# A change to a kernel

A Trainium2 kernel in raw Bass. Each change is traced through the code before it is run; then its result is given, and at the end why.

## The inputs

The reference program's inputs, by name, type and shape:

~~~text
dense_ctx: float32 [512, 16]
ids: int32 [512, 39]
tbl_0: float32 [125000, 16]
tbl_1: float32 [1000, 16]
tbl_2: float32 [1250, 16]
tbl_3: float32 [12500, 16]
tbl_4: float32 [1250, 16]
tbl_5: float32 [1000, 16]
tbl_6: float32 [125000, 16]
tbl_7: float32 [1250, 16]
tbl_8: float32 [1000, 16]
tbl_9: float32 [1000, 16]
tbl_10: float32 [1000, 16]
tbl_11: float32 [12500, 16]
tbl_12: float32 [125000, 16]
tbl_13: float32 [12500, 16]
tbl_14: float32 [1250, 16]
tbl_15: float32 [125000, 16]
tbl_16: float32 [12500, 16]
tbl_17: float32 [1250, 16]
tbl_18: float32 [1250, 16]
tbl_19: float32 [125000, 16]
tbl_20: float32 [1250, 16]
tbl_21: float32 [1250, 16]
tbl_22: float32 [12500, 16]
tbl_23: float32 [1000, 16]
tbl_24: float32 [12500, 16]
tbl_25: float32 [125000, 16]
tbl_26: float32 [1250, 16]
tbl_27: float32 [125000, 16]
tbl_28: float32 [12500, 16]
tbl_29: float32 [125000, 16]
tbl_30: float32 [125000, 16]
tbl_31: float32 [1250, 16]
tbl_32: float32 [1000, 16]
tbl_33: float32 [125000, 16]
tbl_34: float32 [1000, 16]
tbl_35: float32 [125000, 16]
tbl_36: float32 [12500, 16]
tbl_37: float32 [1250, 16]
tbl_38: float32 [12500, 16]
W_top1: float32 [272, 512]
b_top1: float32 [512]
W_top2: float32 [512, 256]
b_top2: float32 [256]
W_top3: float32 [256, 1]
L0_rec_W0: float32 [1521, 128]
L0_rec_W1: float32 [4992, 128]
~~~

## The kernel

This version passes the check below.

~~~python
from contextlib import ExitStack
import concourse.bass as bass
import concourse.mybir as mybir
import numpy as np
F = 39
D = 16
B = 512
O = 128
P = 128
TILES = B // P
SHIFTS = (F + 1) // 2
PER = 3
R = PER * F
PT = -(-SHIFTS // PER)
ROWS = [min(PER, SHIFTS - PER * t) * F for t in range(PT)]
CH = 512
CB = CH // D
CPT = P // CB
CHUNKS = TILES * CPT
SUBS = CH // P
SB = P // D
GW = F + 1
UPC = -(-PT // 2)
UNITS = CHUNKS * UPC
UPT = CPT * UPC
LAG = 2
GOFF = UPC + LAG + 1
GROUPS = [(0, 13), (13, 26), (26, F)]
SPLIT_AT = [4, 9, 12]
X_AT = UPT - 2
S2_STEPS = 12
HID1, HID2, DC = 512, 256, 16
H1T, H2T = HID1 // P, HID2 // P
XJ = 2
PREP = XJ + 2 * CPT
def unit_tiles(p):
    return [t for t in (2 * p, 2 * p + 1) if t < PT]
def build(nc, ids, tables, dense_t, w0_pair, w0_mirror, w1, wt1, bt1, wt2, bt2, wt3, select, ident16, ident32, out):
    f32, bf16, f32r, i32 = mybir.dt.float32, mybir.dt.bfloat16, mybir.dt.float32r, mybir.dt.int32
    ACT, ALU = mybir.ActivationFunctionType, mybir.AluOpType
    ctx = ExitStack()
    with ctx:
        def sb(name, shape, dt=f32):
            return ctx.enter_context(nc.sbuf_tensor(name, shape, dt))
        def bank(name):
            return ctx.enter_context(nc.psum_tensor(name, [P, 512], f32))
        def sem(name):
            return ctx.enter_context(nc.semaphore(name))
        ids_sb = sb("ids_sb", [P, TILES, F], i32)
        emb = sb("emb", [P, TILES, F * D])
        parts = sb("parts", [P, 3, F * D], bf16)
        xs = sb("xs", [R, 2, P, D], bf16)
        xa = sb("xa", [R, 2, P, D])
        sel = sb("sel", [R, PT + 1, R], bf16)
        id16 = sb("id16", [P, P], bf16)
        id32 = sb("id32", [P, P])
        z = sb("z", [R, 2, 2, CH])
        z_hi = sb("z_hi", [R, 3, 2, CH], f32r)
        z_lo = sb("z_lo", [R, 3, 2, CH], f32r)
        w0p = sb("w0p", [R, PT, O])
        w0m = sb("w0m", [R, PT, O])
        w0_hi = sb("w0_hi", [R, PT, O], f32r)
        w0_lo = sb("w0_lo", [R, PT, O], f32r)
        xi = sb("xi", [O, CH])
        xit_hi = sb("xit_hi", [P, 2, CH], f32r)
        xit_lo = sb("xit_lo", [P, 2, CH], f32r)
        xt = sb("xt", [P, 2, 2, SUBS, GW], f32r)
        diag = sb("diag", [P, 2, 2, SUBS, SB, GW], f32r)
        g = sb("g", [O, 2, GW, P])
        w1_sb = sb("w1_sb", [O, F, O])
        z1 = sb("z1", [O, B])
        z2 = sb("z2", [O, B])
        dt_sb = sb("dt_sb", [DC, B])
        wt1_sb = sb("wt1_sb", [P, 2, HID1])
        wt1c_sb = sb("wt1c_sb", [DC, HID1])
        wt2_sb = sb("wt2_sb", [P, H1T, HID2])
        wt3_sb = sb("wt3_sb", [P, H2T])
        bt1_sb = sb("bt1_sb", [P, H1T])
        bt2_sb = sb("bt2_sb", [P, H2T])
        hidden = g[:, 0, :, :].rearrange("p m b -> p (m b)")
        h1 = hidden[:, 0:H1T * B].rearrange("p (k b) -> p k b", b=B)
        h2 = hidden[:, H1T * B:(H1T + H2T) * B].rearrange("p (k b) -> p k b", b=B)
        y_sb = sb("y_sb", [1, B])
        b_bank = [bank(f"b_bank{j}") for j in range(3)]
        l1_bank = bank("l1_bank")
        xit_bank = bank("xit_bank")
        prep_bank = bank("prep_bank")
        g_bank = bank("g_bank")
        s2_bank = bank("s2_bank")
        prep16 = prep_bank[:, :].bitcast(bf16)
        ids_in = sem("ids_in")
        consts_in = sem("consts_in")
        w0_in = sem("w0_in")
        w1_in = sem("w1_in")
        mlp_in = sem("mlp_in")
        gathered = [[sem(f"gathered{bt}_{k}") for k in range(len(GROUPS))] for bt in range(TILES)]
        hi_cast = sem("hi_cast")
        rest1 = sem("rest1")
        mid_cast = sem("mid_cast")
        lo_cast = sem("lo_cast")
        prep_filled = sem("prep_filled")
        prep_taken = sem("prep_taken")
        xt_hi_done = sem("xt_hi_done")
        w0_summed = sem("w0_summed")
        w0_split = sem("w0_split")
        zeroed = sem("zeroed")
        selected = sem("selected")
        product = sem("product")
        rounded = sem("rounded")
        remainder = sem("remainder")
        l1_used = sem("l1_used")
        xi_copied = sem("xi_copied")
        xi_turned = sem("xi_turned")
        xit_hi_done = sem("xit_hi_done")
        xit_lo_done = sem("xit_lo_done")
        diag_in = [sem(f"diag_in{j}") for j in range(2)]
        g_summed = sem("g_summed")
        g_copied = sem("g_copied")
        s2_done = sem("s2_done")
        z_copied = sem("z_copied")
        mlp_mm = sem("mlp_mm")
        mlp_act = sem("mlp_act")
        y_copied = sem("y_copied")
        y_out = sem("y_out")
        block = ctx.enter_context(nc.Block())
        def x_job(bt, k):
            return PREP * bt + k
        def a_job(bt, c):
            return PREP * bt + XJ + 2 * c
        def xt_job(bt, c):
            return PREP * bt + XJ + 1 + 2 * c
        def q_of(u, j=0):
            return u // UPC * PT + 2 * (u % UPC) + j
        GATE = [0, 3 * P, B]
        MLP_MM = H1T + H2T + 1
        @block.gpsimd
        def _(pool):
            pool.wait_ge(ids_in, 16)
            for bt in range(TILES):
                for k, (lo, hi) in enumerate(GROUPS):
                    for f in range(lo, hi):
                        nc.gpsimd.indirect_dma_start(
                            emb[:, bt, f * D:(f + 1) * D], None, tables[f],
                            bass.IndirectOffsetOnAxis(ids_sb[:, bt, f:f + 1], 0)).then_inc(gathered[bt][k], 16)
        @block.sync
        def _(sp):
            sp.dma_start(ids_sb[:], ids).then_inc(ids_in, 16)
            sp.dma_start(w0p[:], w0_pair.rearrange("t p o -> p t o")).then_inc(w0_in, 16)
            sp.dma_start(w0m[:], w0_mirror.rearrange("t p o -> p t o")).then_inc(w0_in, 16)
            sp.dma_start(sel[:], select).then_inc(consts_in, 16)
            sp.dma_start(id16[:], ident16).then_inc(consts_in, 16)
            sp.dma_start(id32[:], ident32).then_inc(consts_in, 16)
            sp.dma_start(w1_sb[:], w1.rearrange("(m n) o -> n m o", n=O)).then_inc(w1_in, 16)
            sp.dma_start(wt1_sb[:], wt1[0:2 * P, :].rearrange("(k p) h -> p k h", p=P)).then_inc(mlp_in, 16)
            sp.dma_start(wt1c_sb[:], wt1[2 * P:2 * P + DC, :]).then_inc(mlp_in, 16)
            sp.dma_start(wt2_sb[:], wt2.rearrange("(k p) h -> p k h", p=P)).then_inc(mlp_in, 16)
            sp.dma_start(wt3_sb[:], wt3).then_inc(mlp_in, 16)
            sp.dma_start(bt1_sb[:], bt1).then_inc(mlp_in, 16)
            sp.dma_start(bt2_sb[:], bt2).then_inc(mlp_in, 16)
            sp.dma_start(dt_sb[:], dense_t).then_inc(mlp_in, 16)
            sp.wait_ge(zeroed, 3)
            for i in range(CHUNKS):
                sp.wait_ge(prep_taken, xt_job(i // CPT, i % CPT) + 1)
                if i >= 2:
                    sp.wait_ge(g_summed, SUBS * (i - 1))
                for b in range(SB):
                    sp.dma_start(diag[b * D:(b + 1) * D, i % 2, :, :, b, :].bitcast(f32),
                                 xt[b * D:(b + 1) * D, i % 2, :, :, :].bitcast(f32)).then_inc(diag_in[i % 2], 16)
            sp.wait_ge(y_copied, 2)
            sp.dma_start(out.rearrange("b o -> o b"), y_sb[:]).then_inc(y_out, 16)
            sp.wait_ge(y_out, 16)
        @block.scalar
        def _(act):
            def cast_hi(bt, k):
                lo, hi = (x * D for x in GROUPS[k])
                act.wait_ge(gathered[bt][k], 16 * (GROUPS[k][1] - GROUPS[k][0]))
                if bt:
                    act.wait_ge(prep_filled, x_job(bt - 1, XJ - 1) + 1)
                nc.scalar.activation(parts[:, 0, lo:hi], emb[:, bt, lo:hi], ACT.Copy).then_inc(hi_cast, 1)
            def cast_mid(bt, k):
                lo, hi = (x * D for x in GROUPS[k])
                act.wait_ge(rest1, len(GROUPS) * bt + k + 1)
                nc.scalar.activation(parts[:, 1, lo:hi], emb[:, bt, lo:hi], ACT.Copy).then_inc(mid_cast, 1)
            def take_x(bt, k):
                act.wait_ge(prep_filled, x_job(bt, k) + 1)
                nc.scalar.activation(
                    xs[:, bt % 2, :, k * D // XJ:(k + 1) * D // XJ],
                    prep16[0:R, :].rearrange("p (d b) -> p b d", b=P),
                    ACT.Copy).then_inc(prep_taken, 1)
            def take_a(bt, c):
                act.wait_ge(prep_filled, a_job(bt, c) + 1)
                nc.scalar.activation(xa[:, bt % 2, c * CB:(c + 1) * CB, :],
                                     prep_bank[0:R, :].rearrange("p (b d) -> p b d", d=D),
                                     ACT.Copy).then_inc(prep_taken, 1)
            def take_xt(bt, c):
                i = bt * CPT + c
                act.wait_ge(prep_filled, xt_job(bt, c) + 1)
                if i >= 2:
                    act.wait_ge(diag_in[i % 2], 16 * SB * (i // 2))
                nc.scalar.activation(xt[:, i % 2, 0, :, 0:F],
                                     prep_bank[:, 0:SUBS * GW].rearrange("p (s m) -> p s m", m=GW)[:, :, 0:F],
                                     ACT.Copy).then_inc(xt_hi_done, 1)
            for k in range(len(GROUPS)):
                cast_hi(0, k)
                cast_mid(0, k)
            for k in range(XJ):
                take_x(0, k)
            take_a(0, 0)
            for s in range(UNITS + GOFF):
                bt, v = divmod(s, UPT)
                if s < UNITS:
                    n = len(unit_tiles(s % UPC))
                    rows = ROWS[unit_tiles(s % UPC)[0]]
                    act.wait_ge(product, q_of(s, n))
                    if s >= 3:
                        act.wait_ge(l1_used, s - 2)
                    nc.scalar.activation(z_hi[0:rows, s % 3, 0:n, :], z[0:rows, s % 2, 0:n, :],
                                         ACT.Copy).then_inc(rounded, 1)
                j = s - GOFF
                if j >= 0:
                    gt = j // (CPT * SUBS)
                    act.wait_ge(g_summed, j + 1)
                    if gt >= 2 and j % (CPT * SUBS) == 0:
                        act.wait_ge(s2_done, gt - 1)
                        act.wait_ge(z_copied, 2 * (gt - 1))
                    b0 = j % (CPT * SUBS) * SB
                    nc.scalar.activation(g[:, gt % 2, :, b0:b0 + SB],
                                         g_bank[:, 0:SB * GW].rearrange("p (b m) -> p m b", m=GW),
                                         ACT.Copy).then_inc(g_copied, 1)
                if s >= UPC + LAG - 1 and (s - UPC - LAG + 1) % UPC == 0 and (s - UPC - LAG + 1) // UPC < CHUNKS:
                    i = (s - UPC - LAG + 1) // UPC
                    act.wait_ge(l1_used, UPC * (i + 1))
                    if i:
                        act.wait_ge(xi_turned, i)
                    nc.scalar.activation(xi[:], l1_bank[:], ACT.Copy).then_inc(xi_copied, 1)
                if s >= UPC + LAG and (s - UPC - LAG) % UPC == 0 and (s - UPC - LAG) // UPC < CHUNKS:
                    i = (s - UPC - LAG) // UPC
                    act.wait_ge(xi_turned, i + 1)
                    if i >= 2:
                        act.wait_ge(g_summed, SUBS * (i - 1))
                    nc.scalar.activation(xit_hi[:, i % 2, :], xit_bank[:], ACT.Copy).then_inc(xit_hi_done, 1)
                if bt < TILES:
                    if v % UPC == 1:
                        take_xt(bt, v // UPC)
                    if v % UPC == 2 and v // UPC < CPT - 1:
                        take_a(bt, v // UPC + 1)
                if bt + 1 < TILES:
                    for k, at in enumerate(SPLIT_AT):
                        if v == at:
                            cast_hi(bt + 1, k)
                        if v == at + 1:
                            cast_mid(bt + 1, k)
                    if v in (X_AT, X_AT + 1):
                        take_x(bt + 1, v - X_AT)
                    if v == X_AT + 1:
                        take_a(bt + 1, 0)
                if s == UNITS + GOFF - 1:
                    act.wait_ge(mlp_in, 16 * 7)
            def relus(m, w, first, n, bias):
                lo, hi = GATE[m:m + 2]
                for k in range(n):
                    act.wait_ge(mlp_mm, MLP_MM * m + first + k + 1)
                    nc.scalar.activation(w[:, k, lo:hi], b_bank[(first + k) % 3][:, 0:hi - lo], ACT.Relu,
                                         bias=bias[:, k:k + 1]).then_inc(mlp_act, 1)
            for m in range(2):
                relus(m, h1, 0, H1T, bt1_sb)
                relus(m, h2, H1T, H2T, bt2_sb)
        @block.vector
        def _(dve):
            def rest_hi(bt, k):
                lo, hi = (x * D for x in GROUPS[k])
                dve.wait_ge(hi_cast, len(GROUPS) * bt + k + 1)
                nc.vector.tensor_sub(emb[:, bt, lo:hi], emb[:, bt, lo:hi], parts[:, 0, lo:hi]).then_inc(rest1, 1)
            def rest_mid(bt, k):
                lo, hi = (x * D for x in GROUPS[k])
                dve.wait_ge(mid_cast, len(GROUPS) * bt + k + 1)
                if bt:
                    dve.wait_ge(prep_filled, x_job(bt - 1, XJ - 1) + 1)
                nc.vector.tensor_sub(parts[:, 2, lo:hi], emb[:, bt, lo:hi], parts[:, 1, lo:hi]).then_inc(lo_cast, 1)
            nc.vector.memset(diag[:].bitcast(f32), 0.0).then_inc(zeroed, 1)
            nc.vector.memset(xt[:, :, 0, :, F:GW].bitcast(f32), 1.0).then_inc(zeroed, 1)
            nc.vector.memset(xt[:, :, 1, :, F:GW].bitcast(f32), 0.0).then_inc(zeroed, 1)
            dve.wait_ge(w0_in, 32)
            nc.vector.tensor_add(w0p[:], w0p[:], w0m[:]).then_inc(w0_summed, 1)
            dve.wait_ge(w0_summed, 1)
            nc.vector.tensor_copy(w0_hi[:], w0p[:]).then_inc(w0_summed, 1)
            dve.wait_ge(w0_summed, 2)
            nc.vector.tensor_sub(w0_lo[:], w0p[:], w0_hi[:].bitcast(f32)).then_inc(w0_split, 1)
            for k in range(len(GROUPS)):
                rest_hi(0, k)
                rest_mid(0, k)
            def low(u):
                n = len(unit_tiles(u % UPC))
                rows = ROWS[unit_tiles(u % UPC)[0]]
                dve.wait_ge(rounded, u + 1)
                if u >= 3:
                    dve.wait_ge(l1_used, u - 2)
                nc.vector.tensor_sub(z_lo[0:rows, u % 3, 0:n, :], z[0:rows, u % 2, 0:n, :],
                                     z_hi[0:rows, u % 3, 0:n, :].bitcast(f32)).then_inc(remainder, 1)
            for s in range(UNITS + GOFF):
                bt, v = divmod(s, UPT)
                if s < UNITS:
                    c = v // UPC
                    if s >= 2:
                        dve.wait_ge(remainder, s - 1)
                        dve.wait_ge(rounded, s - 1)
                    if s % UPC == 0:
                        dve.wait_ge(prep_taken, a_job(bt, c) + 1)
                    for j, t in enumerate(unit_tiles(s % UPC)):
                        q = q_of(s, j)
                        dve.wait_ge(selected, q + 1)
                        nc.vector.tensor_tensor(
                            z[0:ROWS[t], s % 2, j, :],
                            xa[0:ROWS[t], bt % 2, c * CB:(c + 1) * CB, :].rearrange("p b d -> p (b d)"),
                            b_bank[q % 3][0:ROWS[t], :], ALU.mult).then_inc(product, 1)
                if 1 <= s <= UNITS:
                    low(s - 1)
                if s >= UPC + LAG and (s - UPC - LAG) % UPC == 0 and (s - UPC - LAG) // UPC < CHUNKS:
                    i = (s - UPC - LAG) // UPC
                    dve.wait_ge(xit_hi_done, i + 1)
                    if i >= 2:
                        dve.wait_ge(g_summed, SUBS * (i - 1))
                    nc.vector.tensor_sub(xit_lo[:, i % 2, :], xit_bank[:],
                                         xit_hi[:, i % 2, :].bitcast(f32)).then_inc(xit_lo_done, 1)
                if bt < TILES and v % UPC == 1:
                    i = bt * CPT + v // UPC
                    dve.wait_ge(xt_hi_done, i + 1)
                    if i >= 2:
                        dve.wait_ge(diag_in[i % 2], 16 * SB * (i // 2))
                    nc.vector.tensor_sub(xt[:, i % 2, 1, :, 0:F],
                                         prep_bank[:, 0:SUBS * GW].rearrange("p (s m) -> p s m", m=GW)[:, :, 0:F],
                                         xt[:, i % 2, 0, :, 0:F].bitcast(f32)).then_inc(prep_taken, 1)
                if bt + 1 < TILES:
                    for k, at in enumerate(SPLIT_AT):
                        if v == at:
                            rest_hi(bt + 1, k)
                        if v == at + 1:
                            rest_mid(bt + 1, k)
                done = (s - GOFF - UPT - S2_STEPS + 1)
                if done >= 0 and done % UPT == 0 and done // UPT < TILES - 1:
                    copy_z(nc, dve, done // UPT, g, z1, z2, s2_bank, g_copied, s2_done, z_copied)
            copy_z(nc, dve, TILES - 1, g, z1, z2, s2_bank, g_copied, s2_done, z_copied)
            for m in range(2):
                lo, hi = GATE[m:m + 2]
                dve.wait_ge(mlp_mm, MLP_MM * (m + 1))
                nc.vector.tensor_copy(y_sb[:, lo:hi], l1_bank[0:1, lo:hi]).then_inc(y_copied, 1)
        @block.tensor
        def _(pe):
            def turn_x(bt, k):
                if bt or k:
                    pe.wait_ge(prep_taken, x_job(bt, k))
                if k == 0:
                    pe.wait_ge(lo_cast, len(GROUPS) * (bt + 1))
                for j in range(D // XJ):
                    last = nc.tensor.transpose(prep16[0:R, j * P:(j + 1) * P],
                                               parts[:, :, :].rearrange("p k (m d) -> p (k m) d", d=D)[:, :, k * D // XJ + j],
                                               id16[:])
                last.then_inc(prep_filled, 1)
            def columns(bt, c):
                return xs[:, bt % 2, c * CB:(c + 1) * CB, :].rearrange("p b d -> p (b d)")
            def fill_a(bt, c):
                pe.wait_ge(prep_taken, a_job(bt, c))
                nc.tensor.matmul(prep_bank[0:R, :], sel[:, PT, :], columns(bt, c),
                                 start=True, stop=True).then_inc(prep_filled, 1)
            def turn_a(bt, c):
                pe.wait_ge(prep_taken, xt_job(bt, c))
                for r in range(SUBS):
                    b0 = c * CB + r * SB
                    last = nc.tensor.transpose(prep_bank[:, r * GW:(r + 1) * GW],
                                               xa[0:GW, bt % 2, b0:b0 + SB, :].rearrange("p b d -> p (b d)"),
                                               id32[0:GW, 0:GW])
                last.then_inc(prep_filled, 1)
            def layer1(u):
                i, p = divmod(u, UPC)
                pe.wait_ge(remainder, u + 1)
                if p == 0 and i:
                    pe.wait_ge(xi_copied, i)
                for j, t in enumerate(unit_tiles(p)):
                    k = ROWS[t]
                    first, final = t == 0, t == PT - 1
                    nc.tensor.matmul(l1_bank[:], w0_hi[0:k, t, :], z_hi[0:k, u % 3, j, :], start=first, stop=False)
                    nc.tensor.matmul(l1_bank[:], w0_hi[0:k, t, :], z_lo[0:k, u % 3, j, :], start=False, stop=False)
                    last = nc.tensor.matmul(l1_bank[:], w0_lo[0:k, t, :], z_hi[0:k, u % 3, j, :],
                                            start=False, stop=final)
                last.then_inc(l1_used, 1)
            def turn_xi(i):
                pe.wait_ge(xi_copied, i + 1)
                if i:
                    pe.wait_ge(xit_lo_done, i)
                for r in range(SUBS):
                    last = nc.tensor.transpose(xit_bank[:, r * P:(r + 1) * P], xi[:, r * P:(r + 1) * P], id32[:])
                last.then_inc(xi_turned, 1)
            def g_block(j):
                i, r = divmod(j, SUBS)
                if r == 0:
                    pe.wait_ge(xit_lo_done, i + 1)
                    pe.wait_ge(diag_in[i % 2], 16 * SB * (i // 2 + 1))
                if j:
                    pe.wait_ge(g_copied, j)
                x_hi, x_lo = (diag[:, i % 2, h, r, :, :].rearrange("p b m -> p (b m)") for h in range(2))
                y_hi, y_lo = (w[:, i % 2, r * P:(r + 1) * P] for w in (xit_hi, xit_lo))
                o = g_bank[:, 0:SB * GW]
                nc.tensor.matmul(o, y_hi, x_hi, start=True, stop=False)
                nc.tensor.matmul(o, y_hi, x_lo, start=False, stop=False)
                nc.tensor.matmul(o, y_lo, x_hi, start=False, stop=True).then_inc(g_summed, 1)
            def layer2(bt, first, end):
                if first == 0:
                    pe.wait_ge(g_copied, CPT * SUBS * (bt + 1))
                    if bt:
                        pe.wait_ge(z_copied, 2 * bt)
                for m in range(first, end):
                    last = nc.tensor.matmul(s2_bank[:, 0:P], w1_sb[:, m, :], g[:, bt % 2, m, :],
                                            start=m == 0, stop=m == F - 1)
                if end == F:
                    last.then_inc(s2_done, 1)
            def mlp1(m, k):
                lo, hi = GATE[m:m + 2]
                used = (H1T + H2T) * m + k
                if used >= 3:
                    pe.wait_ge(mlp_act, used - 2)
                o = b_bank[k % 3][:, 0:hi - lo]
                h = slice(k * P, (k + 1) * P)
                nc.tensor.matmul(o, wt1c_sb[:, h], dt_sb[:, lo:hi], start=True, stop=False)
                nc.tensor.matmul(o, wt1_sb[:, 0, h], z1[:, lo:hi], start=False, stop=False)
                nc.tensor.matmul(o, wt1_sb[:, 1, h], z2[:, lo:hi], start=False, stop=True).then_inc(mlp_mm, 1)
            def mlp2(m):
                lo, hi = GATE[m:m + 2]
                pe.wait_ge(mlp_act, (H1T + H2T) * m + H1T)
                for k in range(H2T):
                    for kk in range(H1T):
                        last = nc.tensor.matmul(b_bank[(H1T + k) % 3][:, 0:hi - lo], wt2_sb[:, kk, k * P:(k + 1) * P],
                                                h1[:, kk, lo:hi], start=kk == 0, stop=kk == H1T - 1)
                    last.then_inc(mlp_mm, 1)
            def mlp3(m):
                lo, hi = GATE[m:m + 2]
                pe.wait_ge(mlp_act, (H1T + H2T) * (m + 1))
                if m:
                    pe.wait_ge(y_copied, 1)
                for k in range(H2T):
                    last = nc.tensor.matmul(l1_bank[0:1, lo:hi], wt3_sb[:, k:k + 1], h2[:, k, lo:hi],
                                            start=k == 0, stop=k == H2T - 1)
                last.then_inc(mlp_mm, 1)
            pe.wait_ge(consts_in, 48)
            for k in range(XJ):
                turn_x(0, k)
            fill_a(0, 0)
            pe.wait_ge(w0_split, 1)
            pe.wait_ge(w1_in, 16)
            share = [F * k // S2_STEPS for k in range(S2_STEPS + 1)]
            for s in range(UNITS + GOFF):
                bt, v = divmod(s, UPT)
                if s < UNITS:
                    for j, t in enumerate(unit_tiles(s % UPC)):
                        q = q_of(s, j)
                        if q >= 3:
                            pe.wait_ge(product, q - 2)
                        nc.tensor.matmul(b_bank[q % 3][0:ROWS[t], :], sel[:, t, 0:ROWS[t]], columns(bt, v // UPC),
                                         start=True, stop=True).then_inc(selected, 1)
                if s == UNITS:
                    pe.wait_ge(mlp_in, 16 * 7)
                if LAG <= s < UNITS + LAG:
                    layer1(s - LAG)
                if s >= UPC + LAG and (s - UPC - LAG) % UPC == 0 and (s - UPC - LAG) // UPC < CHUNKS:
                    turn_xi((s - UPC - LAG) // UPC)
                if s >= GOFF:
                    g_block(s - GOFF)
                tile, k = divmod(s - GOFF - UPT, UPT)
                if tile >= 0 and k < S2_STEPS:
                    layer2(tile, share[k], share[k + 1])
                if bt < TILES:
                    if v % UPC == 1:
                        turn_a(bt, v // UPC)
                    if v % UPC == 2 and v // UPC < CPT - 1:
                        fill_a(bt, v // UPC + 1)
                if bt + 1 < TILES:
                    if v in (X_AT, X_AT + 1):
                        turn_x(bt + 1, v - X_AT)
                    if v == X_AT + 1:
                        fill_a(bt + 1, 0)
            pe.wait_ge(z_copied, 2 * (TILES - 1))
            for k in range(H1T):
                mlp1(0, k)
            layer2(TILES - 1, 0, F)
            mlp2(0)
            mlp3(0)
            pe.wait_ge(z_copied, 2 * TILES)
            for k in range(H1T):
                mlp1(1, k)
            mlp2(1)
            mlp3(1)
def copy_z(nc, dve, bt, g, z1, z2, s2_bank, g_copied, s2_done, z_copied):
    cols = slice(bt * P, (bt + 1) * P)
    dve.wait_ge(g_copied, CPT * SUBS * (bt + 1))
    nc.vector.tensor_copy(z1[:, cols], g[:, bt % 2, F, :]).then_inc(z_copied, 1)
    dve.wait_ge(s2_done, bt + 1)
    nc.vector.tensor_copy(z2[:, cols], s2_bank[:, 0:P]).then_inc(z_copied, 1)
def _pair_rows():
    n = np.arange(F)
    pair = np.zeros((PT, R), np.int64)
    mirror = np.full((PT, R), -1, np.int64)
    for k in range(SHIFTS):
        t, j = divmod(k, PER)
        m = (n + k) % F
        pair[t, j * F:(j + 1) * F] = n * F + m
        if k:
            mirror[t, j * F:(j + 1) * F] = m * F + n
    return pair, mirror
def _selections():
    s = np.zeros((R, PT + 1, R), np.float32)
    for t in range(PT + 1):
        for j in range(PER):
            for n in range(F):
                m = n if t == PT else (n + PER * t + j) % F
                s[m::F, t, j * F + n] = 1.0
    return s
def kernel(**inputs):
    import concourse.bacc as bacc
    import ml_dtypes
    from concourse.bass_utils import run_bass_kernel_spmd
    a = {k: np.asarray(v) for k, v in inputs.items()}
    pair, mirror = _pair_rows()
    w0 = a["L0_rec_W0"]
    w0_pair = np.zeros((PT, R, O), w0.dtype)
    w0_mirror = np.zeros((PT, R, O), w0.dtype)
    for t in range(PT):
        w0_pair[t, :ROWS[t]] = w0[pair[t, :ROWS[t]]]
        has = mirror[t] >= 0
        w0_mirror[t, has] = w0[mirror[t][has]]
    arrays = {
        "ids": np.ascontiguousarray(a["ids"].reshape(TILES, P, F).transpose(1, 0, 2)),
        "dense_t": np.ascontiguousarray(a["dense_ctx"].T),
        "w0_pair": w0_pair,
        "w0_mirror": w0_mirror,
        "w1": a["L0_rec_W1"],
        "wt1": a["W_top1"],
        "bt1": np.ascontiguousarray(a["b_top1"].reshape(H1T, P).T),
        "wt2": a["W_top2"],
        "bt2": np.ascontiguousarray(a["b_top2"].reshape(H2T, P).T),
        "wt3": np.ascontiguousarray(a["W_top3"].reshape(H2T, P).T),
        "select": _selections().astype(ml_dtypes.bfloat16),
        "ident16": np.eye(P, dtype=ml_dtypes.bfloat16),
        "ident32": np.eye(P, dtype=np.float32),
    }
    arrays.update({f"tbl_{f}": a[f"tbl_{f}"] for f in range(F)})
    nc = bacc.Bacc("TRN2", target_bir_lowering=False, num_devices=1)
    aps = {k: nc.dram_tensor(k, v.shape, mybir.dt.from_np(v.dtype), kind="ExternalInput").ap()
           for k, v in arrays.items()}
    tables = [aps.pop(f"tbl_{f}") for f in range(F)]
    out = nc.dram_tensor("y", (B, 1), mybir.dt.float32, kind="ExternalOutput").ap()
    build(nc, tables=tables, out=out, **aps)
    return run_bass_kernel_spmd(nc, [arrays], core_ids=[0]).results[0]["y"]
~~~

## The check

Each version is built for the chip and then run in the instruction-level simulator with its race detector on. The run must end, and the outputs must be finite and agree with the reference within bounds. A version can fail by a data race, a semaphore race, a deadlock, NaN or inf, wrong values, a read of memory that it has not written, or a refusal by the build. The simulator fills memory that was never written with NaN and refuses most reads of bytes that still belong to an earlier tile.

## Change 1, to the kernel above

~~~diff
--- before.py
+++ after.py
@@ -20,21 +20,27 @@
 SUBS = CH // P
 SB = P // D
 GW = F + 1
-UPC = -(-PT // 2)
-UNITS = CHUNKS * UPC
-UPT = CPT * UPC
-LAG = 2
-GOFF = UPC + LAG + 1
+STEPS = CHUNKS * PT
+SPT = CPT * PT
+LAG = 5
+RING = LAG + 2
 GROUPS = [(0, 13), (13, 26), (26, F)]
-SPLIT_AT = [4, 9, 12]
-X_AT = UPT - 2
-S2_STEPS = 12
+COPY_XI = PT - 1 + LAG
+TURN_XI = COPY_XI + 2
+G_AT = [TURN_XI + 2 + r for r in (0, 2, 3, 5)]
+TURN_A = 3
+FILL_A = 4
+LAST = STEPS - PT + G_AT[-1] + 1
+SPLIT_AT = [8, 15, 23]
+X_AT = 25
+S2_AT = SPT - PT + G_AT[-1] + 1
 HID1, HID2, DC = 512, 256, 16
 H1T, H2T = HID1 // P, HID2 // P
 XJ = 2
 PREP = XJ + 2 * CPT
-def unit_tiles(p):
-    return [t for t in (2 * p, 2 * p + 1) if t < PT]
+def chunk_at(s, offset):
+    i, rest = divmod(s - offset, PT)
+    return i if rest == 0 and 0 <= i < CHUNKS else None
 def build(nc, ids, tables, dense_t, w0_pair, w0_mirror, w1, wt1, bt1, wt2, bt2, wt3, select, ident16, ident32, out):
     f32, bf16, f32r, i32 = mybir.dt.float32, mybir.dt.bfloat16, mybir.dt.float32r, mybir.dt.int32
     ACT, ALU = mybir.ActivationFunctionType, mybir.AluOpType
@@ -54,9 +60,9 @@
         sel = sb("sel", [R, PT + 1, R], bf16)
         id16 = sb("id16", [P, P], bf16)
         id32 = sb("id32", [P, P])
-        z = sb("z", [R, 2, 2, CH])
-        z_hi = sb("z_hi", [R, 3, 2, CH], f32r)
-        z_lo = sb("z_lo", [R, 3, 2, CH], f32r)
+        z = sb("z", [R, 3, CH])
+        z_hi = sb("z_hi", [R, RING, CH], f32r)
+        z_lo = sb("z_lo", [R, RING, CH], f32r)
         w0p = sb("w0p", [R, PT, O])
         w0m = sb("w0m", [R, PT, O])
         w0_hi = sb("w0_hi", [R, PT, O], f32r)
@@ -129,8 +135,8 @@
             return PREP * bt + XJ + 2 * c
         def xt_job(bt, c):
             return PREP * bt + XJ + 1 + 2 * c
-        def q_of(u, j=0):
-            return u // UPC * PT + 2 * (u % UPC) + j
+        def g_place(j):
+            return b_bank[0] if j >= SUBS * (CHUNKS - 1) and j % 2 else g_bank
         GATE = [0, 3 * P, B]
         MLP_MM = H1T + H2T + 1
         @block.gpsimd
@@ -206,44 +212,46 @@
             for k in range(XJ):
                 take_x(0, k)
             take_a(0, 0)
-            for s in range(UNITS + GOFF):
-                bt, v = divmod(s, UPT)
-                if s < UNITS:
-                    n = len(unit_tiles(s % UPC))
-                    rows = ROWS[unit_tiles(s % UPC)[0]]
-                    act.wait_ge(product, q_of(s, n))
-                    if s >= 3:
-                        act.wait_ge(l1_used, s - 2)
-                    nc.scalar.activation(z_hi[0:rows, s % 3, 0:n, :], z[0:rows, s % 2, 0:n, :],
-                                         ACT.Copy).then_inc(rounded, 1)
-                j = s - GOFF
-                if j >= 0:
-                    gt = j // (CPT * SUBS)
-                    act.wait_ge(g_summed, j + 1)
-                    if gt >= 2 and j % (CPT * SUBS) == 0:
-                        act.wait_ge(s2_done, gt - 1)
-                        act.wait_ge(z_copied, 2 * (gt - 1))
-                    b0 = j % (CPT * SUBS) * SB
-                    nc.scalar.activation(g[:, gt % 2, :, b0:b0 + SB],
-                                         g_bank[:, 0:SB * GW].rearrange("p (b m) -> p m b", m=GW),
-                                         ACT.Copy).then_inc(g_copied, 1)
-                if s >= UPC + LAG - 1 and (s - UPC - LAG + 1) % UPC == 0 and (s - UPC - LAG + 1) // UPC < CHUNKS:
-                    i = (s - UPC - LAG + 1) // UPC
-                    act.wait_ge(l1_used, UPC * (i + 1))
-                    if i:
-                        act.wait_ge(xi_turned, i)
-                    nc.scalar.activation(xi[:], l1_bank[:], ACT.Copy).then_inc(xi_copied, 1)
-                if s >= UPC + LAG and (s - UPC - LAG) % UPC == 0 and (s - UPC - LAG) // UPC < CHUNKS:
-                    i = (s - UPC - LAG) // UPC
-                    act.wait_ge(xi_turned, i + 1)
-                    if i >= 2:
-                        act.wait_ge(g_summed, SUBS * (i - 1))
-                    nc.scalar.activation(xit_hi[:, i % 2, :], xit_bank[:], ACT.Copy).then_inc(xit_hi_done, 1)
-                if bt < TILES:
-                    if v % UPC == 1:
-                        take_xt(bt, v // UPC)
-                    if v % UPC == 2 and v // UPC < CPT - 1:
-                        take_a(bt, v // UPC + 1)
+            def round_z(s):
+                rows = ROWS[s % PT]
+                act.wait_ge(product, s + 1)
+                if s >= RING:
+                    act.wait_ge(l1_used, s - RING + 1)
+                nc.scalar.activation(z_hi[0:rows, s % RING, :], z[0:rows, s % 3, :], ACT.Copy).then_inc(rounded, 1)
+            def take_g(j):
+                bt, block = divmod(j, CPT * SUBS)
+                act.wait_ge(g_summed, j + 1)
+                if bt >= 2 and block == 0:
+                    act.wait_ge(s2_done, bt - 1)
+                    act.wait_ge(z_copied, 2 * (bt - 1))
+                nc.scalar.activation(g[:, bt % 2, :, block * SB:(block + 1) * SB],
+                                     g_place(j)[:, 0:SB * GW].rearrange("p (b m) -> p m b", m=GW),
+                                     ACT.Copy).then_inc(g_copied, 1)
+            def take_xi(i):
+                act.wait_ge(l1_used, PT * (i + 1))
+                if i:
+                    act.wait_ge(xi_turned, i)
+                nc.scalar.activation(xi[:], l1_bank[:], ACT.Copy).then_inc(xi_copied, 1)
+            def round_xit(i):
+                act.wait_ge(xi_turned, i + 1)
+                if i >= 2:
+                    act.wait_ge(g_summed, SUBS * (i - 1))
+                nc.scalar.activation(xit_hi[:, i % 2, :], xit_bank[:], ACT.Copy).then_inc(xit_hi_done, 1)
+            for s in range(LAST):
+                bt, v = divmod(s, SPT)
+                if s < STEPS:
+                    round_z(s)
+                for r, at in enumerate(G_AT):
+                    if (i := chunk_at(s, at)) is not None:
+                        take_g(SUBS * i + r)
+                if (i := chunk_at(s, COPY_XI)) is not None:
+                    take_xi(i)
+                if (i := chunk_at(s, TURN_XI)) is not None:
+                    round_xit(i)
+                if (i := chunk_at(s, TURN_A)) is not None:
+                    take_xt(i // CPT, i % CPT)
+                if (i := chunk_at(s, FILL_A)) is not None and (i + 1) % CPT:
+                    take_a(bt, v // PT + 1)
                 if bt + 1 < TILES:
                     for k, at in enumerate(SPLIT_AT):
                         if v == at:
@@ -252,10 +260,9 @@
                             cast_mid(bt + 1, k)
                     if v in (X_AT, X_AT + 1):
                         take_x(bt + 1, v - X_AT)
-                    if v == X_AT + 1:
+                    if v == SPT - 1:
                         take_a(bt + 1, 0)
-                if s == UNITS + GOFF - 1:
-                    act.wait_ge(mlp_in, 16 * 7)
+            act.wait_ge(mlp_in, 16 * 7)
             def relus(m, w, first, n, bias):
                 lo, hi = GATE[m:m + 2]
                 for k in range(n):
@@ -289,56 +296,59 @@
             for k in range(len(GROUPS)):
                 rest_hi(0, k)
                 rest_mid(0, k)
-            def low(u):
-                n = len(unit_tiles(u % UPC))
-                rows = ROWS[unit_tiles(u % UPC)[0]]
-                dve.wait_ge(rounded, u + 1)
-                if u >= 3:
-                    dve.wait_ge(l1_used, u - 2)
-                nc.vector.tensor_sub(z_lo[0:rows, u % 3, 0:n, :], z[0:rows, u % 2, 0:n, :],
-                                     z_hi[0:rows, u % 3, 0:n, :].bitcast(f32)).then_inc(remainder, 1)
-            for s in range(UNITS + GOFF):
-                bt, v = divmod(s, UPT)
-                if s < UNITS:
-                    c = v // UPC
-                    if s >= 2:
-                        dve.wait_ge(remainder, s - 1)
-                        dve.wait_ge(rounded, s - 1)
-                    if s % UPC == 0:
-                        dve.wait_ge(prep_taken, a_job(bt, c) + 1)
-                    for j, t in enumerate(unit_tiles(s % UPC)):
-                        q = q_of(s, j)
-                        dve.wait_ge(selected, q + 1)
-                        nc.vector.tensor_tensor(
-                            z[0:ROWS[t], s % 2, j, :],
-                            xa[0:ROWS[t], bt % 2, c * CB:(c + 1) * CB, :].rearrange("p b d -> p (b d)"),
-                            b_bank[q % 3][0:ROWS[t], :], ALU.mult).then_inc(product, 1)
-                if 1 <= s <= UNITS:
-                    low(s - 1)
-                if s >= UPC + LAG and (s - UPC - LAG) % UPC == 0 and (s - UPC - LAG) // UPC < CHUNKS:
-                    i = (s - UPC - LAG) // UPC
-                    dve.wait_ge(xit_hi_done, i + 1)
-                    if i >= 2:
-                        dve.wait_ge(g_summed, SUBS * (i - 1))
-                    nc.vector.tensor_sub(xit_lo[:, i % 2, :], xit_bank[:],
-                                         xit_hi[:, i % 2, :].bitcast(f32)).then_inc(xit_lo_done, 1)
-                if bt < TILES and v % UPC == 1:
-                    i = bt * CPT + v // UPC
-                    dve.wait_ge(xt_hi_done, i + 1)
-                    if i >= 2:
-                        dve.wait_ge(diag_in[i % 2], 16 * SB * (i // 2))
-                    nc.vector.tensor_sub(xt[:, i % 2, 1, :, 0:F],
-                                         prep_bank[:, 0:SUBS * GW].rearrange("p (s m) -> p s m", m=GW)[:, :, 0:F],
-                                         xt[:, i % 2, 0, :, 0:F].bitcast(f32)).then_inc(prep_taken, 1)
+            def multiply(s):
+                i, t = divmod(s, PT)
+                bt, c = divmod(i, CPT)
+                rows = ROWS[t]
+                if s >= 3:
+                    dve.wait_ge(remainder, s - 2)
+                    dve.wait_ge(rounded, s - 2)
+                if t == 0:
+                    dve.wait_ge(prep_taken, a_job(bt, c) + 1)
+                dve.wait_ge(selected, s + 1)
+                nc.vector.tensor_tensor(z[0:rows, s % 3, :],
+                                        xa[0:rows, bt % 2, c * CB:(c + 1) * CB, :].rearrange("p b d -> p (b d)"),
+                                        b_bank[s % 3][0:rows, :], ALU.mult).then_inc(product, 1)
+            def rest_z(s):
+                rows = ROWS[s % PT]
+                dve.wait_ge(rounded, s + 1)
+                if s >= RING:
+                    dve.wait_ge(l1_used, s - RING + 1)
+                nc.vector.tensor_sub(z_lo[0:rows, s % RING, :], z[0:rows, s % 3, :],
+                                     z_hi[0:rows, s % RING, :].bitcast(f32)).then_inc(remainder, 1)
+            def rest_xit(i):
+                dve.wait_ge(xit_hi_done, i + 1)
+                if i >= 2:
+                    dve.wait_ge(g_summed, SUBS * (i - 1))
+                nc.vector.tensor_sub(xit_lo[:, i % 2, :], xit_bank[:],
+                                     xit_hi[:, i % 2, :].bitcast(f32)).then_inc(xit_lo_done, 1)
+            def rest_xt(i):
+                dve.wait_ge(xt_hi_done, i + 1)
+                if i >= 2:
+                    dve.wait_ge(diag_in[i % 2], 16 * SB * (i // 2))
+                nc.vector.tensor_sub(xt[:, i % 2, 1, :, 0:F],
+                                     prep_bank[:, 0:SUBS * GW].rearrange("p (s m) -> p s m", m=GW)[:, :, 0:F],
+                                     xt[:, i % 2, 0, :, 0:F].bitcast(f32)).then_inc(prep_taken, 1)
+            for s in range(LAST):
+                bt, v = divmod(s, SPT)
+                if s < STEPS:
+                    multiply(s)
+                if 1 <= s <= STEPS:
+                    rest_z(s - 1)
+                if (i := chunk_at(s, TURN_XI)) is not None:
+                    rest_xit(i)
+                if (i := chunk_at(s, TURN_A)) is not None:
+                    rest_xt(i)
                 if bt + 1 < TILES:
                     for k, at in enumerate(SPLIT_AT):
                         if v == at:
                             rest_hi(bt + 1, k)
                         if v == at + 1:
                             rest_mid(bt + 1, k)
-                done = (s - GOFF - UPT - S2_STEPS + 1)
-                if done >= 0 and done % UPT == 0 and done // UPT < TILES - 1:
-                    copy_z(nc, dve, done // UPT, g, z1, z2, s2_bank, g_copied, s2_done, z_copied)
+                tile, k = divmod(s - S2_AT, SPT)
+                if k == SPT - 1 and 0 <= tile < TILES - 2:
+                    copy_z(nc, dve, tile, g, z1, z2, s2_bank, g_copied, s2_done, z_copied)
+            copy_z(nc, dve, TILES - 2, g, z1, z2, s2_bank, g_copied, s2_done, z_copied)
             copy_z(nc, dve, TILES - 1, g, z1, z2, s2_bank, g_copied, s2_done, z_copied)
             for m in range(2):
                 lo, hi = GATE[m:m + 2]
@@ -370,19 +380,16 @@
                                                xa[0:GW, bt % 2, b0:b0 + SB, :].rearrange("p b d -> p (b d)"),
                                                id32[0:GW, 0:GW])
                 last.then_inc(prep_filled, 1)
-            def layer1(u):
-                i, p = divmod(u, UPC)
-                pe.wait_ge(remainder, u + 1)
-                if p == 0 and i:
+            def layer1(s):
+                i, t = divmod(s, PT)
+                k = ROWS[t]
+                pe.wait_ge(remainder, s + 1)
+                if t == 0 and i:
                     pe.wait_ge(xi_copied, i)
-                for j, t in enumerate(unit_tiles(p)):
-                    k = ROWS[t]
-                    first, final = t == 0, t == PT - 1
-                    nc.tensor.matmul(l1_bank[:], w0_hi[0:k, t, :], z_hi[0:k, u % 3, j, :], start=first, stop=False)
-                    nc.tensor.matmul(l1_bank[:], w0_hi[0:k, t, :], z_lo[0:k, u % 3, j, :], start=False, stop=False)
-                    last = nc.tensor.matmul(l1_bank[:], w0_lo[0:k, t, :], z_hi[0:k, u % 3, j, :],
-                                            start=False, stop=final)
-                last.then_inc(l1_used, 1)
+                nc.tensor.matmul(l1_bank[:], w0_hi[0:k, t, :], z_hi[0:k, s % RING, :], start=t == 0, stop=False)
+                nc.tensor.matmul(l1_bank[:], w0_hi[0:k, t, :], z_lo[0:k, s % RING, :], start=False, stop=False)
+                nc.tensor.matmul(l1_bank[:], w0_lo[0:k, t, :], z_hi[0:k, s % RING, :],
+                                 start=False, stop=t == PT - 1).then_inc(l1_used, 1)
             def turn_xi(i):
                 pe.wait_ge(xi_copied, i + 1)
                 if i:
@@ -395,11 +402,15 @@
                 if r == 0:
                     pe.wait_ge(xit_lo_done, i + 1)
                     pe.wait_ge(diag_in[i % 2], 16 * SB * (i // 2 + 1))
-                if j:
+                if j >= SUBS * (CHUNKS - 1) + 2:
+                    pe.wait_ge(g_copied, j - 1)
+                elif j == SUBS * (CHUNKS - 1) + 1:
+                    pe.wait_ge(product, STEPS)
+                elif j:
                     pe.wait_ge(g_copied, j)
                 x_hi, x_lo = (diag[:, i % 2, h, r, :, :].rearrange("p b m -> p (b m)") for h in range(2))
                 y_hi, y_lo = (w[:, i % 2, r * P:(r + 1) * P] for w in (xit_hi, xit_lo))
-                o = g_bank[:, 0:SB * GW]
+                o = g_place(j)[:, 0:SB * GW]
                 nc.tensor.matmul(o, y_hi, x_hi, start=True, stop=False)
                 nc.tensor.matmul(o, y_hi, x_lo, start=False, stop=False)
                 nc.tensor.matmul(o, y_lo, x_hi, start=False, stop=True).then_inc(g_summed, 1)
@@ -446,37 +457,35 @@
             fill_a(0, 0)
             pe.wait_ge(w0_split, 1)
             pe.wait_ge(w1_in, 16)
-            share = [F * k // S2_STEPS for k in range(S2_STEPS + 1)]
-            for s in range(UNITS + GOFF):
-                bt, v = divmod(s, UPT)
-                if s < UNITS:
-                    for j, t in enumerate(unit_tiles(s % UPC)):
-                        q = q_of(s, j)
-                        if q >= 3:
-                            pe.wait_ge(product, q - 2)
-                        nc.tensor.matmul(b_bank[q % 3][0:ROWS[t], :], sel[:, t, 0:ROWS[t]], columns(bt, v // UPC),
-                                         start=True, stop=True).then_inc(selected, 1)
-                if s == UNITS:
-                    pe.wait_ge(mlp_in, 16 * 7)
-                if LAG <= s < UNITS + LAG:
+            share = [F * k // SPT for k in range(SPT + 1)]
+            for s in range(LAST):
+                bt, v = divmod(s, SPT)
+                if s < STEPS:
+                    if s >= 3:
+                        pe.wait_ge(product, s - 2)
+                    rows = ROWS[s % PT]
+                    nc.tensor.matmul(b_bank[s % 3][0:rows, :], sel[:, s % PT, 0:rows], columns(bt, v // PT),
+                                     start=True, stop=True).then_inc(selected, 1)
+                if LAG <= s < STEPS + LAG:
                     layer1(s - LAG)
-                if s >= UPC + LAG and (s - UPC - LAG) % UPC == 0 and (s - UPC - LAG) // UPC < CHUNKS:
-                    turn_xi((s - UPC - LAG) // UPC)
-                if s >= GOFF:
-                    g_block(s - GOFF)
-                tile, k = divmod(s - GOFF - UPT, UPT)
-                if tile >= 0 and k < S2_STEPS:
+                if (i := chunk_at(s, TURN_XI)) is not None:
+                    turn_xi(i)
+                for r, at in enumerate(G_AT):
+                    if (i := chunk_at(s, at)) is not None:
+                        g_block(SUBS * i + r)
+                tile, k = divmod(s - S2_AT, SPT)
+                if 0 <= tile < TILES - 1:
                     layer2(tile, share[k], share[k + 1])
-                if bt < TILES:
-                    if v % UPC == 1:
-                        turn_a(bt, v // UPC)
-                    if v % UPC == 2 and v // UPC < CPT - 1:
-                        fill_a(bt, v // UPC + 1)
+                if (i := chunk_at(s, TURN_A)) is not None:
+                    turn_a(i // CPT, i % CPT)
+                if (i := chunk_at(s, FILL_A)) is not None and (i + 1) % CPT:
+                    fill_a(bt, v // PT + 1)
                 if bt + 1 < TILES:
                     if v in (X_AT, X_AT + 1):
                         turn_x(bt + 1, v - X_AT)
-                    if v == X_AT + 1:
+                    if v == SPT - 1:
                         fill_a(bt + 1, 0)
+            pe.wait_ge(mlp_in, 16 * 7)
             pe.wait_ge(z_copied, 2 * (TILES - 1))
             for k in range(H1T):
                 mlp1(0, k)
~~~

### Trace

1. Hunks in order.
 - Constants: PT=7, STEPS=112, SPT=28, LAG=5, RING=7, COPY_XI=11, TURN_XI=13, G_AT=[15,17,18,20], LAST=112-7+20+1=126, S2_AT=42, X_AT=25. `unit_tiles` becomes `chunk_at`.
 - Buffers: `z` has 3 slots of one tile, `z_hi`/`z_lo` have 7.
 - `g_place(j)` sends odd j >= 60 to `b_bank[0]`.
 - ACT: `round_z`, `take_g`, `take_xi`, `round_xit`, with `take_a(bt+1,0)` moved to v=27 and the `mlp_in` wait after the loop.
 - DVE: `multiply`, `rest_z`, `rest_xit`, `rest_xt`; the copy_z for TILES-2 moves after the loop.
 - PE: `layer1` per tile, new waits in `g_block`, layer2 in 28 shares, `mlp_in` wait after the loop.

2. Space. `z` falls from 8192 to 6144 bytes per partition. `z_hi` and `z_lo` grow from 12288 to 14336 each, net +2048. The running total of all SBUF tensors comes to about 203.4 thousand bytes, against about 212,800 usable (about 208 KiB). There are about 9.4 thousand bytes left. It fits. There are still eight PSUM banks.

3. z ring. `multiply(s)` writes z[s%3] after `remainder` >= s-2 and `rounded` >= s-2, which are exactly rest_z(s-3) and round_z(s-3). At s=3 both waits are 1. At s=111 both are 109, with rest_z(108) issued in DVE iteration 109. `b_bank[s%3]` is refilled after `product` >= s-2, the multiply of s-3. Rows are 117, or 78 at t=6, and the consumers use the same `ROWS[s % PT]`, so no unwritten row is read.

4. z_hi/z_lo ring. `round_z(7)` waits `l1_used` >= 1, layer1(0), which itself waited `remainder` >= 1; so the DVE's read of slot 0 is also ordered. `rest_z(7)` has the same wait. PE issues layer1(s-7) in iteration s-2, before the selection matmul of s, so no cycle forms. Layer1(s-5) needs rest_z(s-5), which DVE runs in iteration s-4 after selections up to s-4 only.

5. l1_bank and xi. layer1(7i) runs in iteration 7i+5 and waits `xi_copied` >= i; take_xi(i-1) is ACT iteration 7i+4 and needs `l1_used` >= 7i, given by PE in iteration 7i+4. That order holds. take_xi(i) waits `xi_turned` >= i, from iteration 7i+6, against its own 7i+11. turn_xi(i) at 7i+13 waits copies made at 7i+11 and `xit_lo_done` >= i from 7i+6.

6. Iteration 7i+13 also carries g block 4(i-1)+3. PE issues turn_xi(i) first, then that block; ACT does take_g first, then round_xit(i). PE's waits there refer to earlier iterations, so ACT can proceed. xit_hi slot i%2 was last read by chunk i-2, and `g_summed` >= 4(i-1) covers it. Slot i%2 differs from the one that the block of i-1 reads.

7. prep_bank order. Jobs per tile are x0, x1, a0, xt0, a1, xt1, a2, xt2, a3, xt3. Iterations for tile bt: xt at v=3,10,17,24; a1..a3 at v=4,11,18; next x at 25,26; next a0 at 27. That matches the job numbers. turn_x at v=25 needs `lo_cast` >= 3(bt+2), whose last rest_mid is at v=24. The order of `prep_taken` increments between ACT and DVE remains chained through `prep_filled`.

8. xa and xs reuse. take_a(bt+1,0) overwrites the half used by tile bt-1. ACT has already waited on `product` for all of that tile in round_z, and `prep_filled` follows PE's turn_a. xs is overwritten only after `prep_filled` from turn_x, which PE issued after the older selections.

9. diag and xt. SP for chunk i waits `g_summed` >= 4(i-1), reached at iteration 7i+6; g_block(4i) needs the DMAs at 7i+15. take_xt(i) waits for the DMAs of i-2, which need g blocks of chunk i-4. No cycle is found. The full multiples 128*(i//2) are used, so no partial completion count is read.

10. Layer 2. `layer2(0)` starts at s=42 and waits `g_copied` >= 16; take_g(15) is at 21+20=41. share[1]=1, so `first == 0` happens once. It ends at s=69, as does copy_z(0). take_g(32) at s=71 waits `s2_done` 1 and `z_copied` 2, both available. Tile 1 runs s=70..97; take_g(48) is at s=99. Tile 2 runs s=98..125, and its copy_z follows the loop. No deadlock.

11. The new g placement. j=60 uses g_bank after `g_copied` >= 60. j=61 uses b_bank[0] after `product` >= 112, so all multiplies have read that bank. j=62 uses g_bank after `g_copied` >= 61, that is take_g(60). j=63 uses b_bank[0] after `g_copied` >= 62, that is take_g(61). Inside the loop these close.

12. Who uses b_bank[0] next? After the loop PE does
 `pe.wait_ge(mlp_in, 16 * 7)`, `pe.wait_ge(z_copied, 2 * (TILES - 1))`, then mlp1(0,0), with `used`=0, so `if used >= 3` adds nothing. It writes `b_bank[k % 3][:, 0:hi - lo]` = b_bank[0][:, 0:384]. The outstanding reader is ACT's take_g(63), which reads b_bank[0][:, 0:320] and gives `g_copied` 64.

13. Does `z_copied` >= 6 imply `g_copied` >= 64? The sixth increment is copy_z(2): it waits `g_copied` >= 48 and `s2_done` >= 3. `s2_done` 3 comes from PE at s=125, after g_block(63) in the same iteration. That orders the increment after PE's writes, not after ACT's read. DVE waits for nothing later from ACT: its last ones are rest_z(111) and rest_xit(15), in iterations 112 and 118. `mlp_in` is DMA only. PE's own latest wait on the copies is 62, in g_block(63). The wait `g_copied` >= 64 stands in layer2(3, 0, F), after all four mlp1 calls.

14. So the matmul of mlp1(0,0) and the activation of take_g(63) touch the same bytes of the same bank with no order. In the former code b_bank[0] had only DVE readers, covered through copy_z. The Trainium skill's page "PSUM — Partial Sum Buffer" says that a TensorE write and a ScalarE read in one bank and quadrant at once collide, and asks for a semaphore guard by bank. In time they are also close: g_block(63), a couple of layer2 matmuls and one small DVE copy separate the release from the write.

15. The MLP tail otherwise: h1 and h2 alias g[:,0], used last by tile 2, whose layer2 and z1 copy precede `z_copied` 6. Relu waits on `mlp_mm` follow that. Tile 3 sits in g[:,1]. l1_bank is read by take_xi(15) before mlp3. These close.

16. Weighing: rings, schedule and space hold. The one fault is the unguarded reuse of b_bank[0] by mlp1(0,0) against take_g(63), missing on every schedule as an ordering. The race detector is expected to report it as a data race in PSUM before any value is compared.

Verdict before the run: it fails with a data race (chance of passing: 5 in 100).

### Result

The version failed with a data race.

~~~text
PsumBankConflict: PSUM bank conflict (core 0): PE WRITE(b_bank0) and the earlier Activation READ(b_bank0) both use PSUM bank 0, partitions 0-31, and nothing orders them: the earlier instruction is Activation instruction #272 and engine PE is only synchronized with Activation instructions through #270.
Prior Instruction I-1405 : ACT Activation wait:S[g_summed]>=64 out=[dt.float32@g_set+5240:[[10240, 128], [128, 40], [1, 8]]] in=[dt.float32@b_bank0_set:[[512, 128], [1, 40], [40, 8]], 0, 1, 0] func=ActivationFunctionType.Copy  update:S[g_copied]++1
Current Instruction I-3780 :  PE Matmult wait:S[z_copied]>=6 out=[dt.float32@b_bank0_set:[[512, 128], [1, 384]]] in=[dt.float32@dt_sb_set:[[512, 16], [1, 384]], dt.float32@wt1c_sb_set:[[512, 16], [1, 128]]] start_tensor_calc=True stop_tensor_calc=False tile_size=(32, 128) tile_position=(0, 0) 
~~~

## Trying a fix

Steps 12 to 14 found this fault: I-3780 is the first matmul of mlp1(0, 0), released by z_copied 6; I-1405 is take_g(63), Activation #272. PE knows only #270, take_g(61), through g_copied 62. The write needs g_copied 64.

~~~diff
--- before.py
+++ after.py
@@ -488,4 +488,5 @@
             pe.wait_ge(mlp_in, 16 * 7)
             pe.wait_ge(z_copied, 2 * (TILES - 1))
+            pe.wait_ge(g_copied, CPT * SUBS * TILES)
             for k in range(H1T):
                 mlp1(0, k)
~~~

The count is 4 * 4 * 4 = 64, exactly the number of take_g copies, so PE writes b_bank[0] only after the last read of it. take_g(63) needs only g_summed 64, already issued by PE, and ACT reaches it before its mlp_in wait, so no cycle forms. No memory is added. The remaining risk is a second fault in the MLP tail hidden by this one; the aliases and banks there appear ordered. Chance of passing: 93 in 100.

The patched version passed the check.

The run confirms that one wait for `g_copied` 64 orders copy 63 before the MLP's first write, and that no second fault shows under this checker; the patched version was not run on a chip. The patch cures the fault and gives up only the overlap of `mlp1(0, k)` with copies 62 and 63. The forecast's "only after the last read of it" is too wide: `relus` reads `b_bank[0]` later.

## Why change 1 failed

The deciding rule is the Trainium skill's PSUM page: different engines must be ordered per bank and quadrant. By it a chip could collide, with wrong data or status 1004; not run.

In the passing kernel every g block used `g_bank`, and the products' reads of `b_bank[0]` were ordered before the MLP through the `remainder` waits in `layer1`.

The trace in hindsight. Steps 12 and 13 decided it: they traced the pair of accesses and showed that neither `z_copied` >= 6 nor the wait at 62 closes it.

One side remark in step 14 is false: "`b_bank[0]` had only DVE readers". `relus` on ACT also reads `b_bank[(first + k) % 3]`, though only after `mlp1(0, 0)`. The finding does not depend on it.

The patched version's pass supports, under this checker, the closures of the rings, schedule and space. The sum recounts to 203,392 bytes.

To carry over. When a change gives a PSUM bank a new reader, find the bank's next writer on another engine, also past the end of the loop. Check that the waits ahead of that write order it after the read, directly or through another engine: a count must reach the reader's own increment or one that is ordered after it.
